# Transformer layer on gathered item embeddings with routing of selected tokens

A Trainium2 kernel in raw Bass, and a series of changes to it. Each change is traced through the code, then its result is given.

The kernel handles 128 sequences in 32 groups of `GB` = 4, and `pipeline` runs each engine's `step` so that a step works on several groups at different stages. Pool gathers table rows into `G` by indirect DMA and computes the inverse deviations, TensorE does all matrix products and transposes into PSUM banks, ScalarE and the vector engine empty those banks, and SP moves the softmax maxima. Each stage raises a named semaphore in `S`, and `wait` turns a group number into a count on it, while `ends` waits only when the group number is a Python integer. Towards the end, `rounds` and `select` keep `KEEP` = 63 entries of each row of routing weights, and the weighted block outputs are added to `R` and stored.

## The inputs

The reference program's inputs, by name, type and shape:

~~~text
x: int32 [128, 128]
L0_tok_emb_table: float32 [25001, 64]
L0_tok_geo_table: float32 [25001, 64]
L0_tok_visit_table: float32 [25001, 24]
L0_tok_w_item: float32 [64, 64]
L0_tok_b_item: float32 [64]
L0_tok_w_geo: float32 [64, 64]
L0_tok_b_geo: float32 [64]
L0_tok_w_visit: float32 [24, 64]
L0_tok_b_visit: float32 [64]
L0_tok_w_fuse: float32 [192, 64]
L0_tok_b_fuse: float32 [64]
L0_tok_ln_gamma: float32 [64]
L0_tok_ln_beta: float32 [64]
L0_attn_Wq: float32 [64, 64]
L0_attn_bq: float32 [64]
L0_attn_Wk: float32 [64, 64]
L0_attn_bk: float32 [64]
L0_attn_Wv: float32 [64, 64]
L0_attn_bv: float32 [64]
L0_attn_Wo: float32 [64, 64]
L0_attn_bo: float32 [64]
L0_ffn_attention_mask: float32 [8, 1, 1, 1024]
L0_ffn_wr: float32 [64, 1]
L0_ffn_br: float32 [1]
L0_ffn_w1: float32 [64, 256]
L0_ffn_b1: float32 [256]
L0_ffn_w2: float32 [256, 64]
L0_ffn_b2: float32 [64]
~~~

## The kernel

This version passes the check below. Parts that the changes do not touch are left out, as marked.

~~~python
from contextlib import ExitStack
import concourse.bass as bass
from concourse import mybir
F32 = mybir.dt.float32
F32R = mybir.dt.float32r
BF16 = mybir.dt.bfloat16
I32 = mybir.dt.int32
ALU = mybir.AluOpType
ACT = mybir.ActivationFunctionType
AX = mybir.AxisListType.X
P = 128
D = 64
VD = 24
FEAT = 2 * D + VD
HEADS = 4
HD = D // HEADS
VC = 32
HID = 4 * D
GB = 4
NG = P // GB
GT = GB * P
ROW = P // HEADS
KEEP = P // 2 - 1
LN_EPS = 1e-5
SCALE = HD ** -0.5
LOWEST = -3.0e38
FIRST = 4
TAIL = P - GB * 4
PARTS = ((0, TAIL), (TAIL, P))
DVE_SUMS = ((0, 16), (16, 8), (24, 8), (32, 8), (40, 8), (48, 8), (TAIL, 8), (P - GB, GB))
POOL_SUMS = ((56, 8), (64, 8), (72, 8), (80, 8), (88, 8), (96, 8), (104, 8), (TAIL + 8, 4))
ACT_SCALES = (1, 2, 3)
STORES = "PPPDDPPPPDDDDPDD"
_COLS = [
# ... lines 35 to 44 left out
PACKED = _at
def build(nc, ids, table, turned, packed, out):
    with ExitStack() as ctx:
        def sb(name, shape, dt=F32):
            return ctx.enter_context(nc.sbuf_tensor(name, shape, dt))
        def sem(name):
            return ctx.enter_context(nc.semaphore(name))
# ... lines 52 to 63 left out
        R = sb("R", [P, P, D])
        Y = sb("Y", [P, P, D])
        W = sb("W", [P, P])
        idx = [sb(f"idx{p}", [P, GB], I32) for p in range(2)]
        G = [sb(f"G{p}", [P, GB + 1, FEAT]) for p in range(2)]
# ... lines 69 to 90 left out
        V = [sb(f"V{p}", [P, GB, HEADS, VC]) for p in range(2)]
# ... lines 92 to 113 left out
        psum = ctx.enter_context(nc.psum_tensor("psum", [P, 8, 512], F32))
# ... lines 115 to 121 left out
        S = {n: sem(n) for n in (
# ... lines 123 to 142 left out
        passed = sem("passed")
        def wait(eng, name, per, g, k=None, alone=False):
            k = per if k is None else k
            if type(g) is int:
                if g < 0:
                    return
                if g >= NG:
                    g, k = NG - 1, per
            eng.wait_ge(S[name], g * per + k)
            if alone and type(g) is not int:
                eng.sem_inc(passed, 1)
        def ends(eng, name, per, g, k=None, alone=False):
            if type(g) is int:
                wait(eng, name, per, g, k, alone)
        def on(g):
            return type(g) is not int or 0 <= g < NG
        def of(tile, g):
            return tile[:, bass.ds(g * GB, GB)]
        def pipeline(eng, step, ahead=2):
            turns = (NG - ahead - FIRST) // 2
            for i in range(-2, FIRST):
                step(i, i % 2, i // 2)
            for t in range(turns):
                for odd in range(2):
                    step(t * 2 + (FIRST + odd), odd, t + FIRST // 2)
            for i in range(FIRST + 2 * turns, NG - 2):
                step(i, i % 2, i // 2)
        def late(i):
            return type(i) is int and i >= NG
        def filling(i):
            return type(i) is int and i < 0
        def ffn_bank(d):
            return 1 if late(d + 1) else 6
        Q_BANKS, K_BANKS = (3, 4), (1, 2)
        def two_banks(banks, part=0):
            first, last = banks
            return psum[:, first:last + 1, part * 2 * P:(part + 1) * 2 * P]
        def by_row(tile):
            return tile.rearrange("p (r n) -> p r n", r=2)
        def slot(s):
            at = s % 2 * 2 + s // 2
            return slice(at * P, (at + 1) * P), at
        def wo_bank(e):
            return bank[3] if late(e + 1) else bank[6]
        def items(tile):
            apart = 2 * FEAT + D
            pairs = tile.rearrange("p b f -> p (b f)")[:, 0:2 * apart].rearrange(
                "p (j r) -> p j r", j=2)
            return pairs[:, :, 0:2 * FEAT].rearrange("p j (b f) -> p j b f", b=2)[:, :, :, 0:D]
        def in_pairs(tile):
            return tile[:, :, :].rearrange("p (j b) d -> p j b d", j=2)
        block = ctx.enter_context(nc.Block())
        @block.sync
        def _(sp):
            sp.dma_start(ids_sb[:, :], ids).then_inc(ids_in, 16)
            sp.dma_start(wt[:, :], packed).then_inc(consts_in, 16)
            sp.wait_ge(zeros_ready, 3)
            def step(i, odd, half):
                c = i
                if on(c):
                    wait(sp, "max_t_ready", 1, c)
                    sp.dma_start(q_s[odd][HD:P:ROW, :].rearrange("h (b q) -> h b q", b=GB),
                                 max_t[:, :]).then_inc(S["max_row_in"], 16)
            pipeline(sp, step)
            step(NG - 2, 0, NG // 2 - 1)
            step(NG - 1, 1, NG // 2 - 1)
            def store(first, count):
                sp.dma_start(out[first:first + count, :, :].rearrange("b t d -> t b d"),
                             R[:, first:first + count, :]).then_inc(stored, 16)
            n_dve = n_pool = 0
            for who in STORES:
                if who == "D":
                    sp.wait_ge(summed, n_dve + 1)
                    store(*DVE_SUMS[n_dve])
                    n_dve += 1
                else:
                    sp.wait_ge(pool_summed, n_pool + 1)
                    store(*POOL_SUMS[n_pool])
                    n_pool += 1
            sp.wait_ge(stored, 16 * len(STORES))
        @block.gpsimd
        def _(pool):
            def fetch(g, par):
                wait(pool, "idx_ready", 1, g, alone=True)
                wait(pool, "gt_ready", 1, g - 2, alone=True)
                wait(pool, "gv_ready", 1, g - 2, alone=True)
                wait(pool, "u_ready", 1, g - 2, alone=True)
                for b in range(GB):
                    pool.indirect_dma_start(
                        G[par][:, b, :], None, turned if b >= 2 else table,
                        bass.IndirectOffsetOnAxis(ap=idx[par][:, b:b + 1], axis=0),
                    ).then_inc(gathered[par], 16)
            def rstd(ve, rs, src, dst, g):
                wait(pool, src, 1, g, alone=True)
                pool.tensor_tensor(rs[:, :], ve[:, :], minus_half[:, :], ALU.pow
                                   ).then_inc(S[dst], 1)
            def base(g, par):
                wait(pool, "h1_ready", 1, g - 1, alone=True)
                pool.tensor_tensor(
                    u0[:, :, :], of(valid, g).unsqueeze(2).to_broadcast([P, GB, D]),
                    b_tenth[:, :].unsqueeze(1).to_broadcast([P, GB, D]), ALU.mult
                ).then_inc(S["u0_ready"], 1)
                wait(pool, "u0_ready", 1, g, alone=True)
                pool.tensor_tensor(in_pairs(u), in_pairs(u0), items(G[par][:, :, :]), ALU.add
                                   ).then_inc(S["u_ready"], 1)
            def visit(g, par, g_half):
                pool.wait_ge(gathered[par], g_half * 64 + 64)
                wait(pool, "vt_ready", 1, g - 1, alone=True)
                pool.tensor_copy(gv[:, :, :], G[par][:, 0:GB, 2 * D:FEAT]).then_inc(S["gv_ready"], 1)
            pool.wait_ge(ids_ready, 2)
            fetch(0, 0)
            pool.memset(minus_half[:, :], -0.5)
            pool.memset(neg_max[:, :], 0.0)
            pool.memset(o[:, :, :], 0.0).then_inc(zeros_ready, 1)
            pool.wait_ge(zeros_ready, 1)
            pool.memset(o[:, :, D:D + 1], 1.0).then_inc(zeros_ready, 1)
            for p in range(2):
                pool.memset(V[p][:, :, :, HD + 1:VC], 0.0)
                last = pool.memset(V[p][:, :, :, HD:HD + 1], 1.0)
            last.then_inc(zeros_ready, 1)
            visit(0, 0, 0)
            pool.wait_ge(consts_ready, 1)
            base(0, 0)
            def add_routed(n):
                first, count = POOL_SUMS[n]
                part = slice(first, first + count)
                pool.tensor_tensor(Y[:, part, :], Y[:, part, :],
                                   coef[:, part].unsqueeze(2).to_broadcast([P, count, D]),
                                   ALU.mult).then_inc(pool_scaled, 1)
                pool.wait_ge(pool_scaled, n + 1)
                pool.tensor_tensor(R[:, part, :], R[:, part, :], Y[:, part, :], ALU.add
                                   ).then_inc(pool_summed, 1)
            def weighted(d):
                wait(pool, "x3_ready", 1, d, alone=True)
                wait(pool, "w_ready", 1, d - 1, alone=True)
                pool.tensor_tensor(xw[:, :, :], x3[:, :, :],
                                   w["wr"].unsqueeze(1).to_broadcast([P, GB, D]), ALU.mult
                                   ).then_inc(S["xw_ready"], 1)
            def add_x3(d):
                wait(pool, "x3_ready", 1, d, alone=True)
                pool.tensor_tensor(of(R, d), of(R, d), x3[:, :, :], ALU.add
                                   ).then_inc(S["r_ready"], 1)
            def step(i, odd, half):
                a, d, nxt = i + 2, i - 2, i + 3
                if on(d):
                    rstd(ve3, rs3, "ve3_ready", "rs3_ready", d)
                if on(nxt):
                    fetch(nxt, 1 - odd)
                if on(a):
                    rstd(ve1, rs1, "ve1_ready", "rs1_ready", a)
                if on(nxt):
                    visit(nxt, 1 - odd, half + 1 + odd)
                if on(d):
                    weighted(d)
                if on(d):
                    add_x3(d)
                if on(nxt):
                    base(nxt, 1 - odd)
                if on(a):
                    rstd(ve2, rs2, "ve2_ready", "rs2_ready", a)
            pipeline(pool, step, ahead=3)
            rstd(ve3, rs3, "ve3_ready", "rs3_ready", NG - 4)
            weighted(NG - 4)
            add_x3(NG - 4)
            rstd(ve3, rs3, "ve3_ready", "rs3_ready", NG - 3)
            weighted(NG - 3)
            add_x3(NG - 3)
# ... lines 310 to 328 left out
        def _(act):
            def scale_routed(n):
                act.wait_ge(coef_ready, 1)
                wait(act, "y_ready", 1, TAIL // GB - 1)
                first, count = DVE_SUMS[n]
                for q in range(first, first + count):
                    last = act.activation(Y[:, q, :], Y[:, q, :], ACT.Copy, scale=coef[:, q:q + 1])
                last.then_inc(act_scaled, 1)
            act.wait_ge(consts_ready, 1)
            act.wait_ge(zeros_ready, 3)
            act.activation(table_for[0:1, 2:3], ident[0:1, 0:1], ACT.Gelu)
            def exponentials(c, h):
                ends(act, "pv_ready", 1, c - 1)
                wait(act, "st_ready", HEADS, c, h + 1)
                act.activation(prob[:, :, h, :], bank[h].rearrange("p (b q) -> p b q", b=GB),
                               ACT.Exp, scale=SCALE).then_inc(S["prob_ready"], 1)
            def hidden(d, m):
                ends(act, "f2_ready", 1, d - 1)
                wait(act, "f1_ready", 4, d)
                act.activation(by_row(hid[:, m, :]), two_banks((ffn_bank(d), ffn_bank(d) + 1), m),
                               ACT.Gelu_apprx_tanh, bias=w["b_1"][:, m:m + 1]
                               ).then_inc(S["hid_ready"], 1)
            def gathered_out(a):
                wait(act, "gt_ready", 1, a)
                act.activation(ig_in[:, :], bank[4][:, :], ACT.Copy).then_inc(S["gt_out"], 1)
            def visits_out(a):
                wait(act, "vt_ready", 1, a)
                act.activation(vi_in[0:GB * VD, :], bank[5][0:GB * VD, 0:P], ACT.Copy
                               ).then_inc(S["vt_out"], 1)
            def item_geo(a):
                wait(act, "ig_ready", 1, a)
                act.activation(by_row(cat[:, :]), two_banks((6, 7)), ACT.Gelu, bias=w["b_ig"]
                               ).then_inc(S["cat_ready"], 1)
            def visit(a):
                wait(act, "vi_ready", 1, a)
                act.activation(catv[:, :], bank[4][:, 0:2 * P], ACT.Gelu, bias=w["b_vi"]
                               ).then_inc(S["catv_ready"], 1)
            def values_out(e):
                wait(act, "pv_ready", 1, e)
                act.activation(pv_t[:, :], bank[5][:, :], ACT.Copy
                               ).then_inc(S["pvt_out"], 1)
            def x2_out(b):
                wait(act, "xt_ready", 1, b)
                ends(act, "v_ready", 1, b - 1)
                act.activation(x2t[:, :], bank[4][:, 0:2 * P], ACT.Copy).then_inc(S["x2t_ready"], 1)
            def fuse(a):
                wait(act, "fu_ready", 1, a)
                ends(act, "ft_ready", 1, a - 1)
                act.activation(fused[:, :], bank[6][:, 0:2 * P], ACT.Gelu, bias=w["b_fu"]
                               ).then_inc(S["fused_ready"], 1)
            def maxima_out(c):
                wait(act, "mt_ready", 1, c)
                ends(act, "max_row_in", 16, c - 1)
                act.activation(max_t[:, :], bank[0][0:GB * HEADS, 0:P], ACT.Copy
                               ).then_inc(S["max_t_ready"], 1)
            def x3_out(d):
                wait(act, "x3t_ready", 1, d)
                act.activation(x3t[:, :], bank[ffn_bank(d) + 1][:, 0:2 * P], ACT.Copy
                               ).then_inc(S["x3t_out"], 1)
            def load_for_ffn():
                act.activation(table_for[0:1, 0:1], ident[0:1, 0:1], ACT.Gelu_apprx_tanh)
            def queries_out(b, odd):
                wait(act, "q_ready", 2, b)
                ends(act, "st_ready", HEADS, b - 2)
                act.activation(by_row(q_s[1 - odd][:, :]), two_banks(Q_BANKS),
                               ACT.Identity, bias=w["b_q"]).then_inc(S["qs_ready"], 1)
            def load_for_exp():
                act.activation(table_for[0:1, 1:2], ident[0:1, 0:1], ACT.Exp)
            def step(i, odd, half):
                a, b, c, e, d = i + 2, i + 1, i, i - 1, i - 2
                if on(e):
                    exponentials(e, 2)
                if on(e):
                    exponentials(e, 3)
                if on(e):
                    exponentials(e, 0)
                if on(e):
                    exponentials(e, 1)
                if on(a):
                    gathered_out(a)
                if on(a):
                    visits_out(a)
                if on(a):
                    item_geo(a)
                if on(a):
                    visit(a)
                if on(e):
                    values_out(e)
                if on(b):
                    x2_out(b)
                if on(a):
                    fuse(a)
                if on(c):
                    maxima_out(c)
                if on(d):
                    x3_out(d)
                if on(d):
                    load_for_ffn()
                if on(b):
                    queries_out(b, odd)
                if on(d):
                    hidden(d, 0)
                if on(d):
                    hidden(d, 1)
            pipeline(act, step)
            exponentials(NG - 3, 2)
            exponentials(NG - 3, 3)
            exponentials(NG - 3, 0)
            exponentials(NG - 3, 1)
# ... lines 438 to 469 left out
            hidden(NG - 1, 1)
            scale_routed(3)
        @block.vector
        def _(dve):
            dve.wait_ge(ids_in, 16)
            dve.tensor_scalar(idx_all[:, :], ids_sb[:, :], 0, 25000, ALU.max, ALU.min
                              ).then_inc(ids_ready, 1)
            dve.tensor_scalar(valid[:, :], ids_sb[:, :], 0, None, ALU.not_equal
                              ).then_inc(ids_ready, 1)
            dve.wait_ge(ids_ready, 2)
            dve.tensor_copy(idx[0][:, :], of(idx_all, 0)).then_inc(S["idx_ready"], 1)
            dve.memset(ones[:, :], 1.0)
            dve.wait_ge(consts_in, 16)
            dve.tensor_copy(wo_part[:, 0, :], w["w_o"])
            dve.tensor_copy(ident_bf[:, :], ident)
            dve.tensor_scalar(g_tenth[:, :], w["gamma"], 0.1, None, ALU.mult)
            dve.tensor_scalar(b_tenth[:, :], w["beta"], 0.1, None, ALU.mult
                              ).then_inc(vector_step, 1)
            dve.wait_ge(vector_step, 1)
            dve.tensor_tensor(wo_rest[:, 0, :], w["w_o"], wo_part[:, 0, :], ALU.subtract
                              ).then_inc(vector_step, 1)
            dve.wait_ge(vector_step, 2)
            dve.tensor_copy(wo_part[:, 1, :], wo_rest[:, 0, :]).then_inc(vector_step, 1)
            dve.wait_ge(vector_step, 3)
            dve.tensor_tensor(wo_rest[:, 1, :], wo_rest[:, 0, :], wo_part[:, 1, :], ALU.subtract
                              ).then_inc(vector_step, 1)
            dve.wait_ge(vector_step, 4)
            dve.tensor_copy(wo_part[:, 2, :], wo_rest[:, 1, :]).then_inc(consts_ready, 1)
            setup_steps = 4
            dve.wait_ge(consts_ready, 1)
            dve.wait_ge(zeros_ready, 3)
            def stats(src, st, done, g):
                for b in range(GB):
                    last = dve.bn_stats(st[:, b, :], src(b))
                last.then_inc(S[done], 1)
            def means(st, mv, st_done, mv_done, g):
                wait(dve, st_done, 1, g, alone=True)
                for b in range(GB):
                    last = dve.bn_aggr(mv[:, b, :], st[:, b, :])
                last.then_inc(S[mv_done], 1)
            def variances(mv, ve, mv_done, ve_done, g):
                wait(dve, mv_done, 1, g)
                dve.tensor_scalar(ve[:, :], mv[:, :, 1], LN_EPS, None, ALU.add
                                  ).then_inc(S[ve_done], 1)
            def over_features(column):
                return column.unsqueeze(2).to_broadcast([P, GB, D])
            def center(dst, src, mv, done, g):
                wait(dve, "mv" + done[1:], 1, g)
                dve.tensor_tensor(dst[:, :, :], src, over_features(mv[:, :, 0]), ALU.subtract
                                  ).then_inc(S[done], 1)
            def scale(dst, src, rs, done):
                dve.tensor_tensor(dst[:, :, :], src[:, :, :], over_features(rs[:, :]), ALU.mult
                                  ).then_inc(S[done], 1)
            def kept(g):
                return lambda s: R[:, bass.ds(g * GB + s, 1), :].rearrange("p b d -> p (b d)")
            ft = bank[5][:, 0:GB * D].rearrange("p (b d) -> p b d", b=GB)
            n = [setup_steps]
            def done(ins):
                n[0] += 1
                ins.then_inc(vector_step, 1)
                dve.wait_ge(vector_step, n[0])
            def take_weights(part):
                rows = slice(0, PARTS[part][1] - PARTS[part][0])
                dve.wait_ge(wT_ready, part + 1)
                done(dve.tensor_scalar(wt_rank[rows, :], bank[4 * (1 - part)][rows, 0:P],
                                       w["br"][rows, :], None, ALU.add))
            def rounds(part, r0, r1):
                rows = slice(0, PARTS[part][1] - PARTS[part][0])
                for r in range(r0, r1):
                    src = left if r else wt_rank
                    done(dve.max(top[rows, :], src[rows, :]))
                    done(dve.match_replace(left[rows, :], top[rows, :], src[rows, :], LOWEST))
            def select(part):
                rows = slice(0, PARTS[part][1] - PARTS[part][0])
                done(dve.max(top[rows, :], left[rows, :]))
                done(dve.memset(top[rows, KEEP % 8:8], LOWEST))
                done(dve.match_replace(left[rows, :], top[rows, :], left[rows, :], LOWEST))
                dve.scalar_tensor_tensor(coef_t[rows, :], left[rows, :], LOWEST, wt_rank[rows, :],
                                         ALU.is_equal, ALU.mult).then_inc(coefT_ready, 1)
            def take_coef(part):
                dve.wait_ge(cT_ready, part + 1)
                first, end = PARTS[part]
                dve.tensor_copy(coef[:, first:end], bank[4][:, 0:end - first]
                                ).then_inc(coef_ready, 1)
                dve.wait_ge(coef_ready, part + 1)
            def add_routed(n):
                first, count = DVE_SUMS[n]
                part = slice(first, first + count)
                if n in ACT_SCALES:
                    dve.wait_ge(act_scaled, ACT_SCALES.index(n) + 1)
                else:
                    dve.tensor_tensor(Y[:, part, :], Y[:, part, :],
                                      coef[:, part].unsqueeze(2).to_broadcast([P, count, D]),
                                      ALU.mult).then_inc(scaled, 1)
                    dve.wait_ge(scaled, n + 1 - sum(m < n for m in ACT_SCALES))
                dve.tensor_tensor(R[:, part, :], R[:, part, :], Y[:, part, :], ALU.add
                                  ).then_inc(summed, 1)
            def ffn_out(d):
                wait(dve, "f2_ready", 1, d)
                dve.tensor_tensor(
                    of(Y, d), bank[ffn_bank(d) + 1][:, 0:GB * D].rearrange("p (b d) -> p b d", b=GB),
                    w["b2"].unsqueeze(1).to_broadcast([P, GB, D]), ALU.add
                ).then_inc(S["y_ready"], 1)
            def residual(d):
                wait(dve, "wo_ready", 1, d)
                dve.tensor_tensor(of(R, d), of(R, d),
                                  wo_bank(d)[:, 0:GB * D].rearrange("p (b d) -> p b d", b=GB),
                                  ALU.add).then_inc(S["h2_ready"], 1)
            def maxima(c, heads):
                for h in heads:
                    wait(dve, "s_ready", HEADS, c, h + 1)
                    dve.tensor_reduce(neg_max[:, GB * h:GB * h + GB],
                                      bank[h].rearrange("p (b k) -> p b k", b=GB),
                                      AX, ALU.max, negate=True).then_inc(S["max_ready"], 1)
            pv = bank[5][:, :].rearrange("p (b h d) -> p b h d", b=GB, h=HEADS)
            def next_indices(n, odd):
                dve.tensor_copy(idx[1 - odd][:, :], of(idx_all, n)
                                ).then_inc(S["idx_ready"], 1)
            def norm2(b):
                wait(dve, "rs2_ready", 1, b)
                ends(dve, "xt_ready", 1, b - 1)
                wait(dve, "c2_ready", 1, b)
                scale(x2, c2, rs2, "x2_ready")
            def norm3(d):
                wait(dve, "rs3_ready", 1, d)
                ends(dve, "r_ready", 1, d - 1)
                ends(dve, "x3t_ready", 1, d - 1)
                wait(dve, "c3_ready", 1, d)
                scale(x3, c3, rs3, "x3_ready")
            def sums(e):
                wait(dve, "pb_ready", 1, e)
                dve.reciprocal(rsum[:, :, :], pv[:, :, :, HD]).then_inc(S["rsum_ready"], 1)
            def divide(e):
                wait(dve, "rsum_ready", 1, e)
                ends(dve, "ot_ready", 1, e - 1)
                dve.tensor_tensor(
                    o[:, :, 0:D].rearrange("p b (h d) -> p b h d", h=HEADS), pv[:, :, :, 0:HD],
                    rsum[:, :, :].unsqueeze(3).to_broadcast([P, GB, HEADS, HD]), ALU.mult
                ).then_inc(S["o_ready"], 1)
            def keys_out(b, odd):
                wait(dve, "k_ready", 2, b)
                ends(dve, "st_ready", HEADS, b - 2)
                dve.tensor_scalar(by_row(k_s[1 - odd][:, :]), two_banks(K_BANKS), w["b_k"],
                                  None, ALU.add).then_inc(S["ks_ready"], 1)
            def attention_out(e):
                wait(dve, "ot_ready", 1, e)
                dve.tensor_copy(o_t[:, :], bank[0][:, 0:2 * P].bitcast(BF16)
                                ).then_inc(S["o_t_ready"], 1)
            def with_gamma(a):
                wait(dve, "c1_ready", 1, a)
                dve.tensor_tensor(t1[:, :, :], c1[:, :, :],
                                  g_tenth[:, :].unsqueeze(1).to_broadcast([P, GB, D]), ALU.mult
                                  ).then_inc(S["t1_ready"], 1)
            def v_out(b, odd):
                wait(dve, "v_ready", 1, b)
                ends(dve, "pv_ready", 1, b - 2)
                dve.tensor_tensor(
                    V[1 - odd][:, :, :, 0:HD],
                    bank[4][:, 0:GB * D].rearrange("p (b h d) -> p b h d", b=GB, h=HEADS),
                    w["bv"].rearrange("p (h d) -> p h d", h=HEADS).unsqueeze(1).to_broadcast(
                        [P, GB, HEADS, HD]), ALU.add).then_inc(S["v_out"], 1)
            def masked(a):
                wait(dve, "t1_ready", 1, a, alone=True)
                ends(dve, "u_ready", 1, a)
                wait(dve, "rs1_ready", 1, a, alone=True)
                dve.tensor_tensor(rm1[:, :], rs1[:, :], of(valid, a), ALU.mult
                                  ).then_inc(S["rm1_ready"], 1)
            def norm1(a):
                wait(dve, "rm1_ready", 1, a, alone=True)
                scale(s1, t1, rm1, "s1_ready")
            def rows(a):
                wait(dve, "s1_ready", 1, a)
                dve.tensor_tensor(of(R, a), s1[:, :, :], u[:, :, :], ALU.add
                                  ).then_inc(S["h1_ready"], 1)
            def sums3(e):
                wait(dve, "h2_ready", 1, e, alone=True)
                stats(kept(e), st3, "st3_ready", e)
            def route(d):
                wait(dve, "xw_ready", 1, d)
                dve.tensor_reduce(of(W, d), xw[:, :, :], AX, ALU.add
                                  ).then_inc(S["w_ready"], 1)
            def step(i, odd, half):
                a, b, c, e, d = i + 2, i + 1, i, i - 1, i - 2
                if on(i + 3):
                    next_indices(i + 3, odd)
                if on(d):
                    center(c3, of(R, d), mv3, "c3_ready", d)
                if on(b):
                    norm2(b)
                if on(d):
                    norm3(d)
                if on(c):
                    maxima(c, (1,))
                if on(e):
                    sums(e)
                if on(e):
                    divide(e)
                if on(b):
                    keys_out(b, odd)
                if on(e):
                    attention_out(e)
                if on(a):
                    wait(dve, "ft_ready", 1, a, alone=True)
                    stats(lambda s: ft[:, s, :], st1, "st1_ready", a)
                if on(a):
                    means(st1, mv1, "st1_ready", "mv1_ready", a)
                if on(a):
                    variances(mv1, ve1, "mv1_ready", "ve1_ready", a)
                if on(a):
                    center(c1, ft, mv1, "c1_ready", a)
                if on(a):
                    with_gamma(a)
# ... lines 682 to 693 left out
                if on(a):
                    wait(dve, "h1_ready", 1, a, alone=True)
                    stats(kept(a), st2, "st2_ready", a)
                if on(e):
# ... lines 698 to 705 left out
                    variances(mv3, ve3, "mv3_ready", "ve3_ready", e)
                if on(b):
                    maxima(b, (0,))
                if on(b):
                    maxima(b, (2,))
                if on(a):
                    center(c2, of(R, a), mv2, "c2_ready", a)
                if on(b):
                    maxima(b, (3,))
                if on(d):
                    route(d)
            pipeline(dve, step, ahead=3)
            take_weights(0)
            center(c3, of(R, NG - 4), mv3, "c3_ready", NG - 4)
            norm2(NG - 1)
            norm3(NG - 4)
            maxima(NG - 2, (1,))
            sums(NG - 3)
            divide(NG - 3)
            keys_out(NG - 1, 0)
# ... lines 726 to 780 left out
        @block.tensor
        def _(pe):
            mm = nc.tensor.matmul
            def keep_busy(columns):
                mm(bank[0][:, 0:columns], ident, wt[:, 0:columns], start=True, stop=True)
            pe.wait_ge(consts_in, 16)
            for n in range(3):
                keep_busy(4 * P)
            pe.wait_ge(consts_ready, 1)
            pe.wait_ge(zeros_ready, 3)
            def attention_t(e):
                wait(pe, "o_ready", 1, e)
                wait(pe, "max_t_ready", 1, e + 1)
                for s in range(GB):
                    last = mm(bank[0][:, s * D:(s + 1) * D].bitcast(BF16),
                              o[:, s, :], ident_bf[:, :], start=True, stop=True,
                              is_transpose=True)
                last.then_inc(S["ot_ready"], 1)
            def project(e):
# ... lines 800 to 810 left out
            def ffn_second(d):
                wait(pe, "hid_ready", 2, d)
                for s in range(GB):
                    for m in range(2):
                        last = mm(bank[ffn_bank(d) + 1][:, s * D:(s + 1) * D],
                                  hid[:, m, slot(s)[0]], w["w_2"][:, m * D:(m + 1) * D],
                                  start=(m == 0), stop=(m == 1))
                last.then_inc(S["f2_ready"], 1)
            def weights_t(part):
                first, end = PARTS[part]
                wait(pe, "w_ready", 1, end // GB - 1)
                wait(pe, "v_out", 1, NG - 2 + part)
                mm(bank[4 * (1 - part)][0:end - first, 0:P], W[:, first:end], ident,
                   start=True, stop=True, is_transpose=True).then_inc(wT_ready, 1)
            def coefficients(part):
                rows = slice(0, PARTS[part][1] - PARTS[part][0])
                pe.wait_ge(coefT_ready, part + 1)
                mm(bank[4][:, rows], coef_t[rows, :], ident[rows, rows],
                   start=True, stop=True, is_transpose=True).then_inc(cT_ready, 1)
            def values(odd):
                for s in range(GB):
                    for h in range(HEADS):
                        last = mm(bank[5][h * VC:(h + 1) * VC, s * P:(s + 1) * P],
                                  V[1 - odd][:, s, h, :], prob[:, slot(s)[1], h, :],
                                  start=True, stop=True, tile_position=(0, h * VC))
                last.then_inc(S["pv_ready"], 1)
            def values_back(e):
                wait(pe, "pvt_out", 1, e)
                for s in range(GB):
                    last = mm(bank[5][:, s * P:(s + 1) * P], pv_t[:, s * P:(s + 1) * P], ident,
                              start=True, stop=True, is_transpose=True)
                last.then_inc(S["pb_ready"], 1)
            def scores_t(odd, at):
                tok = slice(at * P, (at + 1) * P)
                for h in range(HEADS):
# ... lines 846 to 848 left out
                    if at == GB - 1:
                        last.then_inc(S["st_ready"], 1)
            def gathered_t(a, odd, half):
                pe.wait_ge(gathered[odd], (half + 1) * 64 + 64)
                wait(pe, "v_out", 1, a - 2)
                for s in range(GB):
                    last = mm(bank[4][:, s * P:(s + 1) * P], G[odd][:, s, 0:2 * D], ident,
                              start=True, stop=True, is_transpose=True)
                last.then_inc(S["gt_ready"], 1)
            def visits_t(a):
                wait(pe, "gv_ready", 1, a)
                wait(pe, "c1_ready", 1, a - 1)
                mm(bank[5][0:GB * VD, 0:P], gv[:, :, :].rearrange("p b d -> p (b d)"), ident,
                   start=True, stop=True, is_transpose=True).then_inc(S["vt_ready"], 1)
            def scores(c, odd):
                wait(pe, "ks_ready", 1, c)
                wait(pe, "qs_ready", 1, c)
                wait(pe, "prob_ready", HEADS, c - 1)
                for at in range(GB):
                    tok = slice(at * P, (at + 1) * P)
                    for h in range(HEADS):
                        rows = slice(ROW * h, ROW * h + ROW)
                        last = mm(bank[h][:, tok], q_s[odd][rows, tok], k_s[odd][rows, tok],
                                  start=True, stop=True, tile_position=(ROW * h, 0))
                        if at == GB - 1:
                            last.then_inc(S["s_ready"], 1)
            def item_geo(a):
                wait(pe, "gt_out", 1, a, alone=True)
                wait(pe, "h2_ready", 1, a - 4, alone=True)
                wait(pe, "y_ready", 1, a - 5, alone=True)
                for n in range(2):
                    for r in range(2):
                        rows = slice(r * D, r * D + D)
                        m = (n + r) % 2
                        last = mm(bank[6 + n][m * D:(m + 1) * D, 0:2 * P], w["w_ig"][rows, m * D:(m + 1) * D],
                                  ig_in[rows, n * 2 * P:(n + 1) * 2 * P], start=True, stop=True,
                                  tile_position=(r * D, m * D))
                last.then_inc(S["ig_ready"], 1)
            def visit(a):
                wait(pe, "vt_out", 1, a)
                for n in range(2):
                    last = mm(bank[4][:, n * P:(n + 1) * P],
                              w["w_vi"][0:GB * VD, n * P:(n + 1) * P], vi_in[0:GB * VD, :],
                              start=True, stop=True)
                last.then_inc(S["vi_ready"], 1)
            def values_of(e, odd):
                ends(pe, "prob_ready", GB, e)
                ends(pe, "v_out", 1, e)
                wait(pe, "vt_out", 1, e + 3)
                values(odd)
# ... lines 899 to 907 left out
            def x2_t(b):
                wait(pe, "x2_ready", 1, b)
                ends(pe, "catv_ready", 1, b + 1)
                for j in range(2):
                    last = mm(bank[4][:, j * P:(j + 1) * P],
                              x2[:, 2 * j:2 * j + 2, :].rearrange("p r d -> p (r d)"),
                              ident, start=True, stop=True, is_transpose=True)
                last.then_inc(S["xt_ready"], 1)
            def x3_t(d):
                wait(pe, "x3_ready", 1, d)
                ends(pe, "cat_ready", 1, d + 4)
                for j in range(2):
                    last = mm(bank[ffn_bank(d) + 1][:, j * P:(j + 1) * P],
                              x3[:, 2 * j:2 * j + 2, :].rearrange("p r d -> p (r d)"),
                              ident, start=True, stop=True, is_transpose=True)
                last.then_inc(S["x3t_ready"], 1)
            def maxima_t(c):
                wait(pe, "max_ready", GB, c)
                mm(bank[0][:, 0:P], neg_max[:, :], ident, start=True, stop=True,
                   is_transpose=True).then_inc(S["mt_ready"], 1)
# ... lines 928 to 959 left out
            def scores_back(c, odd):
                wait(pe, "max_row_in", 16, c)
                wait(pe, "o_t_ready", 1, c - 1)
                wait(pe, "qs_ready", 1, c + 1)
                wait(pe, "ks_ready", 1, c + 1)
                for at in range(GB):
                    scores_t(odd, at)
            def v_product(b):
                wait(pe, "qs_ready", 1, b)
                for j in range(2):
                    last = mm(bank[4][:, j * P:(j + 1) * P], x2t[:, j * P:(j + 1) * P],
                              w["w_v"], start=True, stop=True)
                last.then_inc(S["v_ready"], 1)
            def step(i, odd, half):
                a, b, c, e, d = i + 2, i + 1, i, i - 1, i - 2
                if on(a):
                    gathered_t(a, odd, half)
                if on(a):
                    visits_t(a)
                if filling(i):
                    keep_busy(2 * P)
                if on(c):
                    scores(c, odd)
                if on(a):
                    item_geo(a)
                if on(a):
                    visit(a)
                if filling(i):
                    keep_busy(2 * P)
                if on(e):
                    values_of(e, odd)
                if on(a):
                    fuse(a)
                if filling(i):
                    keep_busy(2 * P)
                if on(b):
                    x2_t(b)
                if on(e):
                    values_back(e)
                if on(d):
                    x3_t(d)
                if on(c):
                    maxima_t(c)
                if on(b):
                    queries(b)
                if on(b):
                    keys(b)
                if on(e):
                    attention_t(e)
                if on(a):
                    fused_t(a)
                if filling(i):
                    keep_busy(2 * P)
                if on(d):
                    ffn_first(d)
                if on(c):
                    scores_back(c, odd)
                if on(b):
                    v_product(b)
                if on(e):
                    project(e)
                if on(d):
                    ffn_second(d)
            pipeline(pe, step)
            scores(NG - 2, 0)
            wait(pe, "c1_ready", 1, NG - 1)
            values_of(NG - 3, 0)
            weights_t(0)
            x2_t(NG - 1)
            values_back(NG - 3)
            x3_t(NG - 4)
            maxima_t(NG - 2)
            queries(NG - 1)
            keys(NG - 1)
            attention_t(NG - 3)
            ffn_first(NG - 4)
            scores_back(NG - 2, 0)
# ... lines 1037 to 1062 left out
def kernel(x, L0_tok_emb_table, L0_tok_geo_table, L0_tok_visit_table, L0_tok_w_item,
# ... lines 1064 to 1072 left out
    def per_head(wt):
        wide = np.zeros((wt.shape[0], HEADS, ROW), np.float32)
        wide[:, :, :HD] = wt.reshape(wt.shape[0], HEADS, HD)
        return wide.reshape(wt.shape[0], P)
# ... lines 1077 to 1110 left out
    args = [nc.dram_tensor(n, a.shape, mybir.dt.from_np(a.dtype), kind="ExternalInput").ap()
            for n, a in arrays.items()]
    out = nc.dram_tensor("out", (P, P, D), F32, kind="ExternalOutput").ap()
# ... lines 1114 to 1117 left out
~~~

## The check

Each version is built for the chip and then run in the instruction-level simulator with its race detector on. The run must end, and the outputs must be finite and agree with the reference within bounds. A version can fail by a data race (a PSUM bank conflict among them), a semaphore race, a deadlock, NaN or inf, wrong values, a read of memory that it has not written, or a refusal by the build. The simulator fills memory that was never written with NaN and refuses most reads of bytes that still belong to an earlier tile.

## Change 1, to the kernel above

~~~diff
--- before.py
+++ after.py
@@ -169,6 +169,8 @@
                 step(i, i % 2, i // 2)
         def late(i):
             return type(i) is int and i >= NG
+        def starting(i):
+            return type(i) is int and i < FIRST
         def filling(i):
             return type(i) is int and i < 0
         def ffn_bank(d):
@@ -290,12 +292,12 @@
                     fetch(nxt, 1 - odd)
                 if on(a):
                     rstd(ve1, rs1, "ve1_ready", "rs1_ready", a)
+                if on(d):
+                    weighted(d)
+                if on(d):
+                    add_x3(d)
                 if on(nxt):
                     visit(nxt, 1 - odd, half + 1 + odd)
-                if on(d):
-                    weighted(d)
-                if on(d):
-                    add_x3(d)
                 if on(nxt):
                     base(nxt, 1 - odd)
                 if on(a):
@@ -408,9 +410,11 @@
                     gathered_out(a)
                 if on(a):
                     visits_out(a)
+                if on(a) and not starting(i):
+                    visit(a)
                 if on(a):
                     item_geo(a)
-                if on(a):
+                if on(a) and starting(i):
                     visit(a)
                 if on(e):
                     values_out(e)
@@ -422,10 +426,10 @@
                     maxima_out(c)
                 if on(d):
                     x3_out(d)
-                if on(d):
-                    load_for_ffn()
                 if on(b):
                     queries_out(b, odd)
+                if on(d):
+                    load_for_ffn()
                 if on(d):
                     hidden(d, 0)
                 if on(d):
@@ -666,6 +670,8 @@
                     divide(e)
                 if on(b):
                     keys_out(b, odd)
+                if on(d):
+                    route(d)
                 if on(e):
                     attention_out(e)
                 if on(a):
@@ -980,9 +986,11 @@
                     keep_busy(2 * P)
                 if on(c):
                     scores(c, odd)
+                if on(a) and not starting(i):
+                    visit(a)
                 if on(a):
                     item_geo(a)
-                if on(a):
+                if on(a) and starting(i):
                     visit(a)
                 if filling(i):
                     keep_busy(2 * P)
~~~

The change moves Pool's `weighted` and `add_x3` before `visit`, puts `visit` before `item_geo` on ScalarE and TensorE after the starting steps, swaps `load_for_ffn` with `queries_out`, and adds a `route(d)` call after `keys_out`. Two things are to be checked: whether `w_ready` rises once per group, as `weighted` and `weights_t` count, and whether `bank[4]` is free when TensorE's `visit` writes it.

`route(d)` raises `w_ready` by 1, and the vector `step` now calls it after `keys_out(b, odd)` and again at its end. `weighted(d)` waits `w_ready` ≥ d and `weights_t(0)` waits ≥ 28, so two rises per group would release both early, a fault in itself. For `bank[4]`, `starting(i)` holds up to i = 3, where TensorE's `visit` still follows `item_geo` and its wait on `gt_out`. The stop comes before i = 4.

Both calls wait `xw_ready` ≥ d + 1, which Pool's `weighted(d)` raises. The first step with d = 0 is `step(2)`, where a = 4. On the vector engine the new `route(0)` waits `xw_ready` ≥ 1, and behind it stands `variances(mv1, ve1, "mv1_ready", "ve1_ready", a)`, which lifts `ve1_ready` from 4 to 5.

On Pool, `rstd(ve1, rs1, "ve1_ready", "rs1_ready", a)` waits `ve1_ready` ≥ 5, and `weighted(0)` stands behind it. Both queues are in order, so each engine waits for an instruction parked behind the other's wait. The circle is closed in the first group, before any double count matters.

Verdict: it deadlocks.

Result: the version deadlocked.

~~~text
DeadlockException: Deadlock detected!
simulate(): machine quiescent with 21 timeline(s) still parked — deadlock:
  core 0 I-1393: parked on SemWait { wait: SyncWait { sync_type: semaphore, id: 151, ant_name: Some("st_ready"), wait_mode: sem_ge_imm, wait_value: Some(11), wait_reg: None }, receive_overhead_ns: 8 }
  core 0 I-1395: parked on DeviceAcquire { device: Engine { engine: Activation, component: WAIT_STAGE }, role: OTHER, parts: DeviceParts { mask: 65535, mode: 0 } }
  core 0 I-2939: parked on SemWait { wait: SyncWait { sync_type: semaphore, id: 167, ant_name: Some("xw_ready"), wait_mode: sem_ge_imm, wait_value: Some(1), wait_reg: None }, receive_overhead_ns: 7 }
  core 0 I-2941: parked on DeviceAcquire { device: Engine { engine: DVE, component: WAIT_STAGE }, role: OTHER, parts: DeviceParts { mask: 65535, mode: 0 } }
[cut]
~~~

## Change 2, to the kernel above

~~~diff
--- before.py
+++ after.py
@@ -169,6 +169,8 @@
                 step(i, i % 2, i // 2)
         def late(i):
             return type(i) is int and i >= NG
+        def starting(i):
+            return type(i) is int and i < FIRST
         def filling(i):
             return type(i) is int and i < 0
         def ffn_bank(d):
@@ -290,12 +292,12 @@
                     fetch(nxt, 1 - odd)
                 if on(a):
                     rstd(ve1, rs1, "ve1_ready", "rs1_ready", a)
+                if on(d):
+                    weighted(d)
+                if on(d):
+                    add_x3(d)
                 if on(nxt):
                     visit(nxt, 1 - odd, half + 1 + odd)
-                if on(d):
-                    weighted(d)
-                if on(d):
-                    add_x3(d)
                 if on(nxt):
                     base(nxt, 1 - odd)
                 if on(a):
@@ -408,9 +410,11 @@
                     gathered_out(a)
                 if on(a):
                     visits_out(a)
+                if on(a) and not starting(i):
+                    visit(a)
                 if on(a):
                     item_geo(a)
-                if on(a):
+                if on(a) and starting(i):
                     visit(a)
                 if on(e):
                     values_out(e)
@@ -422,10 +426,10 @@
                     maxima_out(c)
                 if on(d):
                     x3_out(d)
-                if on(d):
-                    load_for_ffn()
                 if on(b):
                     queries_out(b, odd)
+                if on(d):
+                    load_for_ffn()
                 if on(d):
                     hidden(d, 0)
                 if on(d):
@@ -712,8 +716,6 @@
                     center(c2, of(R, a), mv2, "c2_ready", a)
                 if on(b):
                     maxima(b, (3,))
-                if on(d):
-                    route(d)
             pipeline(dve, step, ahead=3)
             take_weights(0)
             center(c3, of(R, NG - 4), mv3, "c3_ready", NG - 4)
@@ -981,8 +983,10 @@
                 if on(c):
                     scores(c, odd)
                 if on(a):
+                    visit(a)
+                if on(a):
                     item_geo(a)
-                if on(a):
+                if on(a) and starting(i):
                     visit(a)
                 if filling(i):
                     keep_busy(2 * P)
~~~

The change reorders Pool's `weighted`, `add_x3` and `visit`, ScalarE's `visit` and `queries_out`, removes `route(d)` from the vector `step`, and calls TensorE's `visit` before `item_geo`, and again after it while starting. Two things are to be checked: whether `vi_ready` rises once per group, as its ScalarE waiter counts, and whether `W` and `w_ready` advance for every group that `weighted` and `weights_t` await.

In `step(-2)` a is 0 and `starting(i)` is true, so TensorE runs `visit(0)`, `item_geo(0)` and `visit(0)` again. Each `visit` ends in `last.then_inc(S["vi_ready"], 1)`, two rises for one group. ScalarE runs `item_geo(0)` on `ig_ready` ≥ 1 and then `visit(0)` on `vi_ready` ≥ 1, a count the first call already gave.

TensorE's second call waits only `vt_out` ≥ 1, already met, and writes `bank[4][:, n * P:(n + 1) * P]`. ScalarE reads `bank[4][:, 0:2 * P]` ordered behind TensorE's `item_geo` and no later matmul. Write and read meet in bank 4 on the same quadrants. The Trainium skill ("PSUM — Partial Sum Buffer") says the hardware does not arbitrate this and the read can return wrong data.

With `route(d)` gone from the vector `step`, `W` and `w_ready` no longer advance there. `weighted(1)` in Pool's `step(3)` waits `w_ready` ≥ 1 with `rstd(ve2, ...)` for group 5 behind it, and `norm2(5)` in the vector's `step(4)` needs `rs2_ready` ≥ 6. That second fault would deadlock, but five steps after the collision.

Verdict: it fails with a data race.

Result: the version failed with a data race.

~~~text
PsumBankConflict: PSUM bank conflict (core 0): Activation READ(psum) and the earlier PE WRITE(psum) both use PSUM bank 4, partitions 0-31, and nothing orders them: the earlier instruction is PE instruction #17 and engine Activation is only synchronized with PE instructions through #15. Two engines may not access one 2048-byte PSUM bank within the same 32-partition quadrant at the same time, reads included and whether or not their bytes overlap (here partitions 0-127 on PE and 0-127 on Activation): the bank is one single-ported RAM per partition and the hardware does not arbitrate. On trn2 the NEFF runs to completion and NRT reports TRAINIUM_NC_ERROR_TYPE_PSUM_COLLISION (NRT_EXEC_COMPLETED_WITH_ERR, code 1004), a colliding read can return corrupted data and a colliding Activation or DVE write is mostly dropped; measured for every pairing of a PE write, an Activation read or write and a DVE read or write in one block, clean across quadrants and across banks. Order the two with a semaphore wait, or put them on different banks. (neuron-cc's scheduler fences such pairs, in a pass concourse does not run; Tile serializes the accesses to each PSUM bank.)
[cut]
~~~

## Change 3, to the kernel above

This one passes the check and is taken as given; some later changes start from it.

~~~diff
--- before.py
+++ after.py
@@ -162,7 +162,7 @@
             turns = (NG - ahead - FIRST) // 2
             for i in range(-2, FIRST):
                 step(i, i % 2, i // 2)
-            for t in range(turns):
+            with eng.Fori(0, turns) as t:
                 for odd in range(2):
                     step(t * 2 + (FIRST + odd), odd, t + FIRST // 2)
             for i in range(FIRST + 2 * turns, NG - 2):
@@ -497,7 +497,7 @@
             dve.tensor_copy(wo_part[:, 2, :], wo_rest[:, 1, :]).then_inc(consts_ready, 1)
             setup_steps = 4
             dve.wait_ge(consts_ready, 1)
-            dve.wait_ge(zeros_ready, 3)
+            dve.wait_ge(zeros_ready, 2)
             def stats(src, st, done, g):
                 for b in range(GB):
                     last = dve.bn_stats(st[:, b, :], src(b))
~~~

## Change 4, on top of change 3

~~~diff
--- before.py
+++ after.py
@@ -196,7 +196,7 @@
         def _(sp):
             sp.dma_start(ids_sb[:, :], ids).then_inc(ids_in, 16)
             sp.dma_start(wt[:, :], packed).then_inc(consts_in, 16)
-            sp.wait_ge(zeros_ready, 3)
+            sp.wait_ge(zeros_ready, 2)
             def step(i, odd, half):
                 c = i
                 if on(c):
@@ -223,14 +223,17 @@
         @block.gpsimd
         def _(pool):
             def fetch(g, par):
-                wait(pool, "idx_ready", 1, g, alone=True)
+                wait(pool, "idx_ready", 1, g - 3, alone=True)
                 wait(pool, "gt_ready", 1, g - 2, alone=True)
                 wait(pool, "gv_ready", 1, g - 2, alone=True)
                 wait(pool, "u_ready", 1, g - 2, alone=True)
+                gather(idx[par], 0, par)
+            def gather(indices, first, par):
                 for b in range(GB):
                     pool.indirect_dma_start(
                         G[par][:, b, :], None, turned if b >= 2 else table,
-                        bass.IndirectOffsetOnAxis(ap=idx[par][:, b:b + 1], axis=0),
+                        bass.IndirectOffsetOnAxis(
+                            ap=indices[:, first + b:first + b + 1], axis=0),
                     ).then_inc(gathered[par], 16)
             def rstd(ve, rs, src, dst, g):
                 wait(pool, src, 1, g, alone=True)
@@ -250,19 +253,13 @@
                 wait(pool, "vt_ready", 1, g - 1, alone=True)
                 pool.tensor_copy(gv[:, :, :], G[par][:, 0:GB, 2 * D:FEAT]).then_inc(S["gv_ready"], 1)
             pool.wait_ge(ids_ready, 2)
-            fetch(0, 0)
-            pool.memset(minus_half[:, :], -0.5)
-            pool.memset(neg_max[:, :], 0.0)
-            pool.memset(o[:, :, :], 0.0).then_inc(zeros_ready, 1)
-            pool.wait_ge(zeros_ready, 1)
-            pool.memset(o[:, :, D:D + 1], 1.0).then_inc(zeros_ready, 1)
-            for p in range(2):
-                pool.memset(V[p][:, :, :, HD + 1:VC], 0.0)
-                last = pool.memset(V[p][:, :, :, HD:HD + 1], 1.0)
-            last.then_inc(zeros_ready, 1)
+            gather(idx_all, 0, 0)
+            gather(idx_all, GB, 1)
             visit(0, 0, 0)
             pool.wait_ge(consts_ready, 1)
             base(0, 0)
+            wait(pool, "gt_ready", 1, 0)
+            gather(idx_all, 2 * GB, 0)
             def add_routed(n):
                 first, count = POOL_SUMS[n]
                 part = slice(first, first + count)
@@ -286,7 +283,7 @@
                 a, d, nxt = i + 2, i - 2, i + 3
                 if on(d):
                     rstd(ve3, rs3, "ve3_ready", "rs3_ready", d)
-                if on(nxt):
+                if on(nxt) and not filling(i):
                     fetch(nxt, 1 - odd)
                 if on(a):
                     rstd(ve1, rs1, "ve1_ready", "rs1_ready", a)
@@ -335,7 +332,6 @@
                     last = act.activation(Y[:, q, :], Y[:, q, :], ACT.Copy, scale=coef[:, q:q + 1])
                 last.then_inc(act_scaled, 1)
             act.wait_ge(consts_ready, 1)
-            act.wait_ge(zeros_ready, 3)
             act.activation(table_for[0:1, 2:3], ident[0:1, 0:1], ACT.Gelu)
             def exponentials(c, h):
                 ends(act, "pv_ready", 1, c - 1)
@@ -476,9 +472,15 @@
                               ).then_inc(ids_ready, 1)
             dve.tensor_scalar(valid[:, :], ids_sb[:, :], 0, None, ALU.not_equal
                               ).then_inc(ids_ready, 1)
-            dve.wait_ge(ids_ready, 2)
-            dve.tensor_copy(idx[0][:, :], of(idx_all, 0)).then_inc(S["idx_ready"], 1)
             dve.memset(ones[:, :], 1.0)
+            dve.memset(minus_half[:, :], -0.5)
+            dve.memset(neg_max[:, :], 0.0)
+            dve.memset(o[:, :, :], 0.0).then_inc(zeros_ready, 1)
+            for p in range(2):
+                dve.memset(V[p][:, :, :, HD + 1:VC], 0.0)
+                dve.memset(V[p][:, :, :, HD:HD + 1], 1.0)
+            dve.wait_ge(zeros_ready, 1)
+            dve.memset(o[:, :, D:D + 1], 1.0).then_inc(zeros_ready, 1)
             dve.wait_ge(consts_in, 16)
             dve.tensor_copy(wo_part[:, 0, :], w["w_o"])
             dve.tensor_copy(ident_bf[:, :], ident)
@@ -542,10 +544,19 @@
             def select(part):
                 rows = slice(0, PARTS[part][1] - PARTS[part][0])
                 done(dve.max(top[rows, :], left[rows, :]))
-                done(dve.memset(top[rows, KEEP % 8:8], LOWEST))
-                done(dve.match_replace(left[rows, :], top[rows, :], left[rows, :], LOWEST))
-                dve.scalar_tensor_tensor(coef_t[rows, :], left[rows, :], LOWEST, wt_rank[rows, :],
-                                         ALU.is_equal, ALU.mult).then_inc(coefT_ready, 1)
+                least = top[rows, KEEP % 8 - 1:KEEP % 8]
+                dve.tensor_scalar(over[rows, :], wt_rank[rows, :], least, None, ALU.is_gt)
+                done(dve.tensor_scalar(equal[rows, :], wt_rank[rows, :], least, None,
+                                       ALU.is_equal))
+                dve.tensor_reduce(room[rows, :], over[rows, :], AX, ALU.add, negate=True)
+                done(dve.tensor_tensor_scan(order[rows, :], ones[rows, :],
+                                            equal[rows, :], 0.0, ALU.mult, ALU.add))
+                done(dve.tensor_scalar(room[rows, :], room[rows, :], float(KEEP), None, ALU.add))
+                done(dve.scalar_tensor_tensor(order[rows, :], order[rows, :], room[rows, :],
+                                              equal[rows, :], ALU.is_le, ALU.mult))
+                done(dve.tensor_tensor(order[rows, :], order[rows, :], over[rows, :], ALU.add))
+                dve.tensor_tensor(coef_t[rows, :], order[rows, :], wt_rank[rows, :], ALU.mult
+                                  ).then_inc(coefT_ready, 1)
             def take_coef(part):
                 dve.wait_ge(cT_ready, part + 1)
                 first, end = PARTS[part]
@@ -650,7 +661,7 @@
                                   ).then_inc(S["w_ready"], 1)
             def step(i, odd, half):
                 a, b, c, e, d = i + 2, i + 1, i, i - 1, i - 2
-                if on(i + 3):
+                if on(i + 3) and not filling(i):
                     next_indices(i + 3, odd)
                 if on(d):
                     center(c3, of(R, d), mv3, "c3_ready", d)
@@ -1022,9 +1033,8 @@
                     ffn_second(d)
             pipeline(pe, step)
             scores(NG - 2, 0)
-            wait(pe, "c1_ready", 1, NG - 1)
+            weights_t(0)
             values_of(NG - 3, 0)
-            weights_t(0)
             x2_t(NG - 1)
             values_back(NG - 3)
             x3_t(NG - 4)
~~~

The change moves the setup memsets to the vector engine, gathers the first three groups straight from `idx_all`, rewrites `select` with counted ties, and issues `weights_t(0)` before `values_of` in place of the `c1_ready` wait. Two things are to be checked: whether `values_of(NG - 3, 0)` overwrites `bank[5]` only after `center` has read it, and whether every wait on `zeros_ready` matches its number of increments.

`values_of(NG - 3, 0)` writes `bank[5]`, which `center(c1, ft, mv1, "c1_ready", a)` reads through `ft`. `weights_t(0)` now stands ahead of it and waits `w_ready` for index 112 // 4 - 1 = 27, a count of 28. `route(27)` raises that at the end of the vector's `step(29)`, and `center` for a = 31 stands earlier in the same step of a strict FIFO queue. The read is over.

The diff deletes Pool's three increments of `zeros_ready` and adds two on the vector engine's memsets of `o`. SP and the vector engine wait for 2, but TensorE keeps `pe.wait_ge(zeros_ready, 3)` before its first step. The count stops at 2, so `gathered_t(0)` is never issued and `gt_ready` stays 0. Pool parks at `wait(pool, "gt_ready", 1, 0)`, ScalarE at `gathered_out(0)`, and SP at `max_t_ready` ≥ 1.

A second fault lies behind Pool's wait: `gather(idx_all, 2 * GB, 0)` overwrites `G[0]` with no wait that covers `base(0, 0)`, which reads it. Pool never gets that far, so the deadlock is met first.

Verdict: it deadlocks.

Result: the version deadlocked.

~~~text
DeadlockException: Deadlock detected!
simulate(): machine quiescent with 26 timeline(s) still parked — deadlock:
  core 0 I-1000: parked on DeviceAcquire { device: Engine { engine: DVE, component: WAIT_STAGE }, role: OTHER, parts: DeviceParts { mask: 65535, mode: 0 } }
  core 0 I-1001: parked on DeviceAcquire { device: Engine { engine: DVE, component: WAIT_STAGE }, role: OTHER, parts: DeviceParts { mask: 65535, mode: 0 } }
  core 0 I-1002: parked on DeviceAcquire { device: Engine { engine: DVE, component: WAIT_STAGE }, role: OTHER, parts: DeviceParts { mask: 65535, mode: 0 } }
  core 0 I-1004: parked on DeviceAcquire { device: Engine { engine: DVE, component: WAIT_STAGE }, role: OTHER, parts: DeviceParts { mask: 65535, mode: 0 } }
[cut]
~~~

## Change 5, to the kernel above

~~~diff
--- before.py
+++ after.py
@@ -162,7 +162,7 @@
             turns = (NG - ahead - FIRST) // 2
             for i in range(-2, FIRST):
                 step(i, i % 2, i // 2)
-            for t in range(turns):
+            with eng.Fori(0, turns) as t:
                 for odd in range(2):
                     step(t * 2 + (FIRST + odd), odd, t + FIRST // 2)
             for i in range(FIRST + 2 * turns, NG - 2):
@@ -290,8 +290,6 @@
                     fetch(nxt, 1 - odd)
                 if on(a):
                     rstd(ve1, rs1, "ve1_ready", "rs1_ready", a)
-                if on(nxt):
-                    visit(nxt, 1 - odd, half + 1 + odd)
                 if on(d):
                     weighted(d)
                 if on(d):
~~~

The change turns the Python loop over `turns` in `pipeline` into a hardware loop with `eng.Fori`, and removes the `visit` call from Pool's `step`. Two things are to be checked: whether `gv` is filled and `gv_ready` raised once for each group that `fetch` and `visits_t` await, and whether the orderings that `ends` skips for a register index are implied by other waits.

`visit` copies into `gv` and raises `gv_ready`. Setup's `visit(0, 0, 0)` gives 1; with the call gone from `step` the count does not follow the groups. `visits_t(1)` and `fetch(3)` both want 2, so TensorE would park in `step(-1)`, and Pool, whose `rstd(ve1, ...)` for group 1 needs TensorE's later products, in its own `step(-1)`. As for `ends`, steps below i = 4 still run with Python integers, so its waits are live there and the hardware loop plays no part yet.

The removed call also held `pool.wait_ge(gathered[par], g_half * 64 + 64)`, ahead of `base(nxt, 1 - odd)`. In `step(-2)` nxt is 1: `fetch(1, 1)` issues four indirect DMAs into `G[1]`, each adding 16 to `gathered[1]`.

`base(1, 1)` then waits `h1_ready` ≥ 1, which concerns group 0, and `u0_ready` ≥ 2, and reads `items(G[par][:, :, :])`. TensorE's `gathered_t(1)` waits for 64, but that orders TensorE, not Pool, and issuing a DMA is not its completion. The add can read `G[1]` while the gathers write it, a data race. It needs only group 0 as far as `h1_ready`, so a TensorE parked on the missing `gv_ready` does not hold it back.

Verdict: it fails with a data race.

Result: the version failed with a data race.

~~~text
RaceCondition: Single-core race (core 0)
READ(G1) without proper synchronization with prior op WRITE(G1) that updates gathered1 to 16, but this READ only waited on gathered1 >= 0. The prior op is SDMA packets on SWDGE queue 0 (qPoolDynamic) engines 0,1,2,3,4,5,6,7,8,9,10,11,12,13,14,15 (#4 on engine 0).
Prior Instruction I-151 :  PL DMACopy out=[dt.float32@G1_set:[[760, 128], [1, 152]]] in=[dt.float32@table_set:[[152, 25001], [1, 152]], dt.int32@idx1_set:[[4, 128], [1, 1]], R[Pool_last_index_149]] queue=qPoolDynamic mode=Copy oob_is_err=True cce_op=AluOpType.bypass single_packet=False ant_dge_precooked=False  update:S[gathered1]+=16
[cut]
~~~

## Change 6, on top of change 3

~~~diff
--- before.py
+++ after.py
@@ -497,7 +497,7 @@
             dve.tensor_copy(wo_part[:, 2, :], wo_rest[:, 1, :]).then_inc(consts_ready, 1)
             setup_steps = 4
             dve.wait_ge(consts_ready, 1)
-            dve.wait_ge(zeros_ready, 2)
+            dve.wait_ge(zeros_ready, 3)
             def stats(src, st, done, g):
                 for b in range(GB):
                     last = dve.bn_stats(st[:, b, :], src(b))
@@ -542,10 +542,19 @@
             def select(part):
                 rows = slice(0, PARTS[part][1] - PARTS[part][0])
                 done(dve.max(top[rows, :], left[rows, :]))
-                done(dve.memset(top[rows, KEEP % 8:8], LOWEST))
-                done(dve.match_replace(left[rows, :], top[rows, :], left[rows, :], LOWEST))
-                dve.scalar_tensor_tensor(coef_t[rows, :], left[rows, :], LOWEST, wt_rank[rows, :],
-                                         ALU.is_equal, ALU.mult).then_inc(coefT_ready, 1)
+                least = top[rows, KEEP % 8 - 1:KEEP % 8]
+                dve.tensor_scalar(over[rows, :], wt_rank[rows, :], least, None, ALU.is_gt)
+                done(dve.tensor_scalar(equal[rows, :], wt_rank[rows, :], least, None,
+                                       ALU.is_equal))
+                dve.tensor_reduce(room[rows, :], over[rows, :], AX, ALU.add, negate=True)
+                done(dve.tensor_tensor_scan(order[rows, :], ones[rows, :],
+                                            equal[rows, :], 0.0, ALU.mult, ALU.add))
+                done(dve.tensor_scalar(room[rows, :], room[rows, :], float(KEEP), None, ALU.add))
+                done(dve.scalar_tensor_tensor(order[rows, :], order[rows, :], room[rows, :],
+                                              equal[rows, :], ALU.is_le, ALU.mult))
+                done(dve.tensor_tensor(order[rows, :], order[rows, :], over[rows, :], ALU.add))
+                dve.tensor_tensor(coef_t[rows, :], order[rows, :], wt_rank[rows, :], ALU.mult
+                                  ).then_inc(coefT_ready, 1)
             def take_coef(part):
                 dve.wait_ge(cT_ready, part + 1)
                 first, end = PARTS[part]
~~~

The change restores the vector engine's setup wait on `zeros_ready` to 3 and rewrites `select` to compare `wt_rank` with the smallest kept value and count ties in place of the last `match_replace`. Two things are to be checked: whether `order` marks exactly `KEEP` entries of each row when values tie, and whether `over` and `room` are complete before the instructions that read them.

`KEEP` is 63 and `KEEP % 8` is 7. The version it starts from lowers seven more entries in `select`, which makes 63 with 56 already lowered in `left`. So `least`, column 6 of `top`, is the row's 63rd value, an exact copy from `wt_rank`. Let m entries lie above it: m ≤ 62, and m plus the equal entries is at least 63. `room` becomes 63 - m. The scan, state * 1 + `equal`, numbers the equal entries from 1; `ALU.is_le` keeps the first 63 - m, and adding `over` gives m + 63 - m = 63 marks.

`over` carries no increment, but the `equal` comparison behind it is wrapped in `done`, which raises `vector_step` and waits for it. The Trainium skill ("VectorE: DVE Perf Modes") states that a semaphore wait or one intervening operation removes the stale read of a same-engine result; both stand between `over` and the `tensor_reduce` that reads it. The scan's `done` covers `room` in the same way, and each later write of `room` or `order` has its own.

`coefT_ready` rises with the final product, as `coefficients(part)` counts. Pool's three increments meet the wait on `zeros_ready` for 3.

Verdict: it passes the check.

Result: the version passed the check.
